# A change to a kernel

A Trainium2 kernel in raw Bass. Each change is traced through the code before it is run; then its result is given, and at the end why.

## The inputs

From the reference program:

~~~python
kernel_name = 'mk_seq_preln_d1_jaxref_r4_5c19c4'
~~~

The reference program's inputs, by name, type and shape:

~~~text
L0_attn_x: float32 [16, 512, 512]
L0_attn_Wq: float32 [256, 512]
L0_attn_Wk: float32 [256, 512]
L0_attn_Wv: float32 [512, 512]
L0_attn_Wog: float32 [512, 512]
L0_attn_Wig: float32 [8, 512]
L0_attn_big: float32 [8]
L0_attn_Wfg: float32 [8, 512]
L0_attn_bfg: float32 [8]
L0_attn_gamma: float32 [8, 64]
L0_attn_Wout: float32 [512, 512]
L0_ffn_w1: float32 [2048, 512]
L0_ffn_b1: float32 [2048]
L0_ffn_w2: float32 [512, 2048]
L0_ffn_b2: float32 [512]
~~~

## The kernel

This version passes the check below. Parts that the changes do not touch are left out, as marked.

~~~python
from contextlib import ExitStack
import concourse.bass as bass
from concourse import mybir
F32 = mybir.dt.float32
F16 = mybir.dt.float16
I32 = mybir.dt.int32
ALU = mybir.AluOpType
ACT = mybir.ActivationFunctionType
AX = mybir.AxisListType
P = 128
CAP = 15.0
MLSTM_EPS = 1e-6
# ... lines 13 to 28 left out
DVE_L, DVE_A = 3, 6 + 2 + 4 * 5 + 4 + 2
POOL_A = 4
def block_program(nc, x, Wq, Wk, Wv, Wog, Wig, big, Wfg, bfg, gamma, Wout, w1, b1, w2, b2, out):
    B, S, D = x.shape
    QK, DV_ALL = Wq.shape[0], Wv.shape[0]
    NH, DHV = gamma.shape
    DQ = QK // NH
    FF = w1.shape[0]
    T = S // P
    KD = D // P
    NF = FF // P
    HG = NH * DQ // P
    H4 = NH // HG
    VA = DHV + 1
    GATE_F = 32
    GROWS = GATE_F + NH
    ROW_C, ROW_EM, ROW_G = range(3)
    STACK = 2 * 32 + NH
    UNITS = FF * D // (P * D)
# ... lines 48 to 68 left out
    with ExitStack() as ctx:
# ... lines 70 to 73 left out
        def sem(name):
            return ctx.enter_context(nc.semaphore(name))
        wT = sb("wT", [P, 2, KD, 4 * D], F16)
        wgT = sb("wgT", [P, KD, 2, P // 2], F16)
        w1T = sb("w1T", [P, KD, FF], F16)
        w2T = sb("w2T", [P, NF, D], F16)
# ... lines 80 to 83 left out
        ident16 = sb("ident16", [P, P], F16)
        causal = sb("causal", [P, P])
        one = sb("one", [P, 1])
# ... lines 87 to 96 left out
        w12 = sb("w12", [P, 4, 2])
# ... lines 98 to 119 left out
        asums, thr, nthr = (w12[:, i, :] for i in (0, 2, 3))
        scratch = cst[:, :, :, :].rearrange("p c g n -> p (c g n)")
        ones, peaks, peak_col = scratch[:, 0:P], scratch[:, P:P + 7], scratch[:, P + 8:P + 9]
# ... lines 123 to 133 left out
        rows = gT[:, :, :, :].bitcast(F32).rearrange("p a n s -> p (a n s)").rearrange("p (n s) -> p n s", s=D)
        pa, pf = pb("pa"), pb("pf")
        psh = ctx.enter_context(nc.psum_tensor("psh", [P, H4, 512], F32))
        ps, ph = psh[:, 0:2, :], psh[:, 2:4, :]
        peak_rows, peak_all, totals = ph[:, 0, 0:P], ph[:, 1, 0:7], pf[:, 0, 0:2]
        s_wload = [sem(f"s_wload{g}") for g in range(5)]
        s_bias, s_small = sem("s_bias"), sem("s_small")
        s_w12 = [[sem(f"s_w{w}load{n}") for n in range(4)] for w in (1, 2)]
# ... lines 142 to 156 left out
        s_wfree = [sem(f"s_wfree{n}") for n in range(6)]
        s_abs = sem("s_abs")
# ... lines 159 to 170 stand in the diff
        res_loaded, res_last = sem("res_loaded"), sem("res_last")
        r_stored, w_stored = sem("r_stored"), sem("w_stored")
# ... lines 173 to 175 left out
        pa_fill, pf_fill, ps_fill, ph_fill = sem("pa_fill"), sem("pf_fill"), sem("ps_fill"), sem("ph_fill")
        pa_free = [sem("pa_free0"), sem("pa_free1")]
        pf_free = [sem("pf_free0"), sem("pf_free1")]
# ... lines 179 to 214 left out
        def pa_done(b, use):
            return pa_taken(b, use) + 1
        def x_index(b, k):
            return k if b == 0 else KD + X_PAIRS[k // 2] + k
        def ps_done(b, n):
            return at(b, PS_USES[n % 2], PS_USES[n % 2] - HG + n // H4 + 1)
        def in_ps(n):
            return n % H4 < 2
        def score_use(n):
            return U_S + 2 * (n // H4) + n % 2
# ... lines 225 to 232 stand in the diff
            return at(fb, PF_USES, pf_index(fb, use) + 1)
        def pf_taken(fb, use):
            return at(fb, PF, PF_SETUP + pf_index(fb, use) // 2)
        def pf_done(fb, use):
            return at(fb, PF, PF_SETUP + pf_index(fb, use) // 2 + 1)
        def tok(t):
            return slice(t * P, (t + 1) * P)
        HALVES = (slice(0, T // 2), slice(T // 2, T))
        RES_TILES = (slice(0, T // 2), slice(T // 2, T - 1), slice(T - 1, T))
# ... lines 242 to 250 left out
        USES_V, USE_GATE, USES_QK, USES_O, USES_OUT = range(4), 4, range(5, 9), range(9, 13), range(13, 17)
# ... lines 252 to 263 left out
                    x2T[:, :, :, :, :].bitcast(F32).rearrange("p a t k c -> p (a t k c)").rearrange("p (t d) -> p t d", d=D))[n]
        def tern(u):
# ... lines 266 to 273 stand in the diff
        block = ctx.enter_context(nc.Block())
        @block.sync
        def _(sp):
            sp.dma_start(xin[:, :, :], x[0].rearrange("(t p) d -> p t d", p=P)).then_inc(x_loaded, 16)
            for g, parts in enumerate(((Wv,), (Wq, Wk), (Wog,), (Wout,))):
                n = 0
                for w in parts:
                    k = w.shape[0] // P
                    sp.dma_start(group_rows(g)[:, n:n + k, :], w.rearrange("(n p) d -> p n d", p=P)).then_inc(s_wload[g], 16)
                    n += k
                if g == G_V:
                    sp.wait_ge(s_const, 1)
                    sp.dma_start(th[0:NH, :], Wig).then_inc(s_wload[4], 16)
                    sp.dma_start(th[GATE_F:GROWS, :], Wfg).then_inc(s_wload[4], 16)
                    sp.dma_start(gate_bias[0:NH, :], big.unsqueeze(1)).then_inc(s_bias, 16)
                    sp.dma_start(gate_bias[GATE_F:GROWS, :], bfg.unsqueeze(1)).then_inc(s_bias, 16)
# ... lines 290 to 294 left out
            for n in range(4):
                if n == 3:
                    load_w1(sp, G_OUT)
                sp.dma_start(early_w2(n), w2.rearrange("(n p) (c d) -> p n c d", p=P, d=D)[:, n, :, :]).then_inc(s_w2early[n], 16)
            def residual(b, tiles):
                if isinstance(b, int) and b == 0:
                    sp.wait_ge(ps_fill, PS_FILLS)
                    sp.wait_ge(pa_fill, pa_filled(b, score_use(NH - 1)))
                else:
                    sp.wait_ge(part2_ok, at(b - 1, 2, 2))
                sp.dma_start(xres[:, tiles, :], x[b].rearrange("(t p) d -> p t d", p=P)[:, tiles, :]
                             ).then_inc(res_last if tiles == RES_TILES[2] else res_loaded, 16)
            def gate_rows(b):
                sp.wait_ge(r_ok, at(b, 1, 1))
                sp.dma_start(gate_r[b], th[0:NH, :]).then_inc(r_stored, 16)
                sp.wait_ge(gate_act, at(b, 5, 4))
                sp.dma_start(gate_w[b], ge[:, 0:LATE]).then_inc(w_stored, 16)
# ... lines 312 to 317 stand in the diff
                                 .rearrange("p (h s) -> p h s", s=S)).then_inc(r_loaded[g], 16)
                sp.wait_ge(w_stored, at(b, 16, 16))
                for h in range(H4):
                    for g in range(HG):
                        sp.dma_start(qw[h * DQ:(h + 1) * DQ, g, :],
                                     gate_w[b, g * H4 + h, :].partition_broadcast(DQ)).then_inc(w_loaded, 16)
            def load_x(b):
                if b < B:
                    sp.dma_start(xin[:, :, :], x[b].rearrange("(t p) d -> p t d", p=P)).then_inc(x_loaded, 16)
# ... lines 327 to 330 left out
            def transpose_x(b):
                sp.wait_ge(part1_ok, at(b, 1, -1))
                load_x(b + 1)
                sp.wait_ge(pa_fill, pa_filled(b - 1, U_O + KD - 1))
                residual(b - 1, RES_TILES[1])
                sp.dma_start(xT[:, :, :, :, :].rearrange("p a t k c -> p (a t k) c"),
                             parts1.rearrange("p a t d -> p (a t d)"), transpose=True).then_inc(xT_loaded, 16)
            def store(fb, t, wait=True):
                if wait:
                    result_ready(fb, t)
                sp.dma_start(out[fb, tok(t), :], x1b[:, t, :]).then_inc(out_stored[t], 16)
# ... lines 342 to 352 stand in the diff
                    if j == T - 1:
                        residual(b, RES_TILES[2])
                    elif fb is not None:
                        store(fb, j, wait=False)
                    sp.dma_start(hoT[:, j, :, :, :].rearrange("p a k c -> p (a k) c"),
                                 head_parts[j % 2].rearrange("p a d -> p (a d)"),
                                 transpose=True).then_inc(hoT_loaded[j], 16)
                if fb is not None:
                    store(fb, T - 1)
# ... lines 362 to 374 stand in the diff
                transpose_x(b + 1)
                heads_out(b, b - 1)
            gate_rows(B - 1)
            transpose_x2(B - 2)
            residual(B - 1, RES_TILES[1])
# ... lines 380 to 382 left out
            for t in range(T):
                sp.wait_ge(out_stored[t], 16 * B)
        @block.gpsimd
        def _(pool):
# ... lines 387 to 400 left out
            nc.gpsimd.affine_select(out=causal[:, :], in_=causal[:, :], compare_op=ALU.is_ge, fill=MASKED,
                                    base=0, pattern=[[1, P]], channel_multiplier=-1).then_inc(s_pchain, 1)
            pool.wait_ge(s_pchain, 2)
            nc.gpsimd.tensor_copy(ident16[:, :], ident[:, :]).then_inc(s_ident, 1)
# ... lines 405 to 417 stand in the diff
                        pool.wait_ge(r_loaded[n // 2], at(b, 16, 16))
                    rows_of = dec[:, 2 * n:2 * n + 2, :].rearrange("p h (t s) -> p (h t) s", s=P)
                    nc.gpsimd.tensor_tensor(rows_of, rows_of,
                                            causal[:, :].unsqueeze(1).to_broadcast([P, 2 * T, P]),
                                            ALU.add).then_inc(masked, 1)
            def weigh_queries(b):
                pool.wait_ge(fcol_ok, at(b, 1, 1))
                pool.wait_ge(pa_free[(U_Q + 1) % 2], pa_done(b, U_Q + 1))
                pool.wait_ge(pa_free[U_Q % 2], pa_done(b, U_Q))
# ... lines 427 to 437 left out
            def residual_bias(b, t):
                use = U_Y + t
                pool.wait_ge(pa_free[use % 2], pa_done(b, use))
# ... lines 441 to 453 left out
            def sequence(b, ahead):
                first = isinstance(b, int) and b == 0
# ... lines 456 to 463 stand in the diff
                    gated_lo(b, j - 1)
                    head_norm(b, j)
                gated_lo(b, T - 1)
                for t in range(T):
                    if t == 1 and b + 2 < B:
# ... lines 469 to 476 left out
        def _(act):
# ... lines 478 to 492 left out
            def weights_hi(*uses):
# ... lines 494 to 511 left out
            def absolute_sums2(*quarters):
                for n in quarters:
                    act.wait_ge(s_w2early[n], 16)
                    nc.scalar.activation(early_w2(n), early_w2(n), ACT.Abs, accum_out=asum2[:, n:n + 1]).then_inc(s_abs, 1)
                    sums.next()
            def absolute_sums1(*pairs):
                for n in pairs:
                    act.wait_ge(s_w12[0][n // 2], 16)
                    act.wait_ge(s_abs, sums.n)
                    act.wait_ge(gate_act, 5)
# ... lines 522 to 547 stand in the diff
                    n = x_index(b, k)
                    act.wait_ge(pa_fill, n + 1)
                    nc.scalar.activation(xT[:, HI, :, k, :], by_tile(pa[:, n % 2, :]), ACT.Copy, scale=X_SCALE).then_inc(x_hi, 1)
# ... lines 551 to 557 stand in the diff
            def tokens2_hi(fb, half):
                act.wait_ge(xn2_ok, at(fb, T, half.stop))
                nc.scalar.activation(parts2[:, HI, half, :], xres[:, half, :], ACT.Copy, scale=X_SCALE).then_inc(part2_hi, 1)
            def gates(b, fb):
                def weights_between(*uses):
                    if isinstance(b, int) and b == 0:
                        weights_hi(*uses)
                def sums_between(n):
                    if isinstance(b, int) and b == 0:
# ... lines 567 to 577 stand in the diff
                act.wait_ge(gate_dve, at(b, 4, 2))
# ... lines 579 to 613 left out
            def sigmoids(b):
                for n in (U_O + 2, U_O + 3):
                    act.wait_ge(pa_free[n % 2], pa_done(b, n))
                nc.scalar.activation(sig[:, :, :], sig[:, :, :], ACT.Sigmoid).then_inc(sig_ok, 1)
# ... lines 618 to 627 left out
            def queries(b, *ns):
                if 0 in ns:
                    act.wait_ge(r_stored, at(b, 16, 16))
                    act.wait_ge(w_stored, at(b, 16, 16))
                for n in ns:
                    use = U_Q + n
                    act.wait_ge(pa_fill, pa_filled(b, use))
                    nc.scalar.activation(qT[:, n, :], pa[:, use % 2, :], ACT.Copy,
                                         scale=evac[:, W_GELU:W_GELU + 1]).then_inc(pa_free[use % 2], 1)
            def decay(b, first):
# ... lines 638 to 640 left out
                for h in (first, first + 1):
                    for j in range(T):
                        last = nc.scalar.activation(dec[:, h, tok(j)], dec[:, h, tok(j)], ACT.Exp,
                                                    bias=gtok[:, j, ROW_C, h:h + 1])
# ... lines 645 to 662 left out
            def squares(b, j):
                act.wait_ge(ph_free, at(b, PH_USES, U_H + j + 1))
                nc.scalar.activation(square, cent[j % 2].rearrange("p (a s) -> p a s", a=2), ACT.Square).then_inc(sq_ok, 1)
            def gated_hi(b, j):
                act.wait_ge(gated_ok, at(b, T, j + 1))
                if j >= 2:
                    act.wait_ge(hoT_loaded[j - 2], at(b, 16, 16))
                nc.scalar.activation(head_parts[j % 2][:, HI, :], cent[j % 2], ACT.Copy).then_inc(ho_hi, 1)
            def sequence(b, fb, ahead):
                run_f = fb is not None
# ... lines 673 to 675 left out
                if run_f:
                    keys(b, 1)
                    gate_columns(b)
# ... lines 679 to 699 stand in the diff
                output_gate(b, 1)
                decay(b, 4)
                decay(b, 6)
                output_gate(b, 2, 3)
# ... lines 704 to 744 stand in the diff
            split_hi(0, range(KD))
            weights_hi(*USES_V)
            weights_hi(USE_GATE)
            replace_rows(G_V)
            absolute_sums2(0)
# ... lines 750 to 754 left out
            act.wait_ge(gs_ok, at(B - 1, NF, 0))
# ... lines 756 to 758 left out
        def _(dve):
# ... lines 760 to 813 left out
            def weights_lo(*uses):
                for n in uses:
# ... lines 816 to 825 left out
                    nc.vector.scalar_tensor_tensor(lo, src, scale, hi, ALU.mult, ALU.subtract).then_inc(s_wfree[w_bank(n)], 1)
            def thresholds():
                dve.wait_ge(s_abs, 4 + UNITS // 2)
                nc.vector.tensor_reduce(asums[:, 0:1], asum1[:, :], AX.X, ALU.add)
                nc.vector.tensor_reduce(asums[:, 1:2], asum2[:, :], AX.X, ALU.add).then_inc(s_asum, 1)
                dve.wait_ge(s_allsum, 1)
# ... lines 832 to 860 stand in the diff
                nc.vector.tensor_tensor(dev[:, :], stats[:, :, 2], stats[:, :, 5], ALU.add).then_inc(order, 1)
# ... lines 862 to 878 left out
            def norm_apply(b):
                dve.wait_ge(rstd1_ok, at(b, 1, 1))
                for t in range(T):
                    nc.vector.tensor_scalar(xin[:, t, :], xin[:, t, :], mean[:, t:t + 1], rstd[:, t:t + 1],
                                            ALU.subtract, ALU.mult).then_inc(xn_ok, 1)
            def split_lo(b, ks):
                for k in ks:
                    n = x_index(b, k)
                    dve.wait_ge(x_hi, b * KD + k + 1)
                    nc.vector.scalar_tensor_tensor(xT[:, LO, :, k, :], by_tile(pa[:, n % 2, :]), X_SCALE, xT[:, HI, :, k, :],
                                                   ALU.mult, ALU.subtract).then_inc(pa_free[n % 2], 1)
# ... lines 890 to 1009 left out
            def gated(b, j):
                dve.wait_ge(hn_ok, at(b, T, j + 1))
                if j == 0:
                    dve.wait_ge(sig_ok, at(b, 1, 1))
                    dve.wait_ge(qw_ok, at(b, 1, 1))
                nc.vector.scalar_tensor_tensor(cent[j % 2], cent[j % 2], H_SCALE, sig[:, j, :],
                                               ALU.mult, ALU.mult).then_inc(gated_ok, 1)
# ... lines 1017 to 1049 left out
            def result(fb, t):
                use = U_F2 + t
                dve.wait_ge(pf_fill, pf_filled(fb, use))
                dve.wait_ge(x1b_ok, at(fb, T, t + 1))
                nc.vector.scalar_tensor_tensor(x1b[:, t, :], pf[:, use % 2, :], winv[:, W_GELU:W_GELU + 1], x1b[:, t, :],
                                               ALU.mult, ALU.add).then_inc(pf_free[use % 2], 1)
            def sequence(b, fb, ahead):
                ca = Chain(b, DVE_A)
                run_f = fb is not None
# ... lines 1059 to 1067 left out
                if not run_f:
                    weights_lo(*USES_O[2:4])
                split_parts(b, ca, U_K, kT[:, :, :], k_halves)
                split_parts(b, ca, U_Q, qT[:, :, :], q_halves)
                keys_first(b)
                keys_last(b)
# ... lines 1074 to 1080 stand in the diff
                            gelu_lo(fb, f, b if ahead else None)
                if run_f:
                    if ahead:
# ... lines 1084 to 1146 stand in the diff
            bounds(EARLY, 1)
            split_lo(0, (0, 1))
            scales(EARLY, 1)
            split_lo(0, (2, 3))
            weights_lo(*USES_V)
# ... lines 1152 to 1165 left out
        def _(pe):
            PARTS = ((HI, HI), (HI, LO), (LO, HI))
            def weights(*uses):
                for n in uses:
# ... lines 1170 to 1179 left out
                    for i in range(4):
                        if g is not None:
                            last = nc.tensor.transpose(bank[:, tok(i)], group_rows(g)[:, i, tok(k)], ident[:, :])
                        else:
                            last = nc.tensor.transpose(bank[:, i * GROWS:(i + 1) * GROWS], th[:, tok(i)],
                                                       ident[0:GROWS, 0:GROWS])
                    last.then_inc(s_wfill, 1)
            def maxima(sums, peak_count, step):
                pe.wait_ge(s_sums, sums)
                if peak_count:
                    pe.wait_ge(s_peak, peak_count)
                known = PEAK_COLS[step - 1]
                n = known.stop - known.start
                nc.tensor.transpose(peak_rows[0:n, :], peak[:, known], ident[:, :]).then_inc(s_rows, 1)
                pe.wait_ge(s_rowmax, step)
                nc.tensor.matmul(peak_all[:, 0:n], ones[0:n, :], peaks[0:n, 0:n], start=True, stop=True).then_inc(s_allmax, 1)
            def weight_sums():
                pe.wait_ge(s_asum, 1)
                nc.tensor.matmul(totals, ones, asums, start=True, stop=True).then_inc(s_allsum, 1)
# ... lines 1199 to 1222 stand in the diff
                    pe.wait_ge(pa_free[use % 2], count)
                return pa[:, use % 2, :]
            def take_pf(fb, use):
                pe.wait_ge(pf_free[use % 2], pf_taken(fb, use))
                return pf[:, use % 2, :]
# ... lines 1228 to 1230 left out
            def transposes(b, ks):
                for k in ks:
                    n = x_index(b, k)
                    bank = pa[:, n % 2, :]
                    if n >= 2:
                        pe.wait_ge(pa_free[n % 2], n // 2)
                    for t in range(T):
                        if k == 0:
                            pe.wait_ge(xn_ok, at(b, T, t + 1))
                        last = nc.tensor.transpose(bank[:, tok(t)], xin[:, t, tok(k)], ident[:, :])
                    last.then_inc(pa_fill, 1)
# ... lines 1242 to 1247 left out
            def gates(b):
                bank = take_pa(b, U_GATE)
                for k in range(KD):
                    for part in (HI, LO):
                        last = nc.tensor.matmul(bank, wgT[:, k, :, :].rearrange("p a r -> p (a r)"), xT[:, part, :, k, :],
                                                start=(k == 0 and part == HI), stop=(k == KD - 1 and part == LO))
                last.then_inc(pa_fill, 1)
            def features(b, use, col):
                bank = take_pa(b, use)
                for k in range(KD):
                    for n, (ws, xs) in enumerate(PARTS):
                        last = nc.tensor.matmul(bank, wT[:, ws, k, col:col + P], xT[:, xs, :, k, :],
# ... lines 1260 to 1353 left out
            def project(b, t):
                pe.wait_ge(hoT_loaded[t], at(b, 16, 16))
                tokens(b, U_Y + t, hoT[:, t, :, :, :], C_OUT)
            def transposes2(fb, ks):
                for k in ks:
                    bank = take_pf(fb, U_T2 + k)
                    for t in range(T):
                        if k == 0:
                            pe.wait_ge(xn2_ok, at(fb, T, t + 1))
                        last = nc.tensor.transpose(bank[:, tok(t)], xres[:, t, tok(k)], ident[:, :])
                    last.then_inc(pf_fill, 1)
            def up(fb, f):
                bank = take_pf(fb, U_F1 + f)
                for k in range(KD):
# ... lines 1368 to 1371 left out
                    for part in (HI, LO):
                        last = nc.tensor.matmul(bank, w1T[:, k, tok(f)], x2T[:, part, :, k, :],
                                                start=(k == 0 and part == HI), stop=(k == KD - 1 and part == LO))
                last.then_inc(pf_fill, 1)
            def down(fb, t, fs, b=None, j=None):
# ... lines 1377 to 1379 left out
                for f in fs:
                    if t == 0 and (f % 4 == 0 or f >= NF - 4):
                        pe.wait_ge(gs_ok, at(fb, NF, max(f + 1, min(f + 4, NF - 4))))
                    for part in (HI, LO):
                        last = nc.tensor.matmul(bank, gT[:, part, f, tok(t)], w2T[:, f, :],
# ... lines 1385 to 1391 left out
            def sequence(b, fb, ahead):
                def hidden(*fs):
                    if fb is not None:
                        for f in fs:
                            up(fb, f)
                def model(t, *quarters):
                    if fb is not None:
                        for q in quarters:
                            down(fb, t, QUARTERS[q])
                def chunk(j, t, q):
                    if fb is not None:
                        down(fb, t, QUARTERS[q], b, j)
                    else:
                        chunk_state(b, j)
                        for h in range(NH):
                            chunk_head(b, j, h)
                first = fb is None
                def prepare(*uses):
                    if first:
                        weights(*uses)
# ... lines 1412 to 1417 stand in the diff
                for t in range(T):
                    if t == 0:
                        tokens(b, U_V, xT[:, :, t, :, :], C_V)
                    else:
# ... lines 1422 to 1429 stand in the diff
                    weights_ready(*USES_QK)
                for n in range(HG):
                    features(b, U_K + n, C_QK + QK + n * P)
                    prepare(USES_O[n + 2])
# ... lines 1434 to 1436 left out
                if first:
                    weights_ready(*USES_O)
# ... lines 1439 to 1500 stand in the diff
            transposes(0, (0, 1))
            maxima(2, 0, 1)
            transposes(0, (2, 3))
            weights(USE_GATE)
# ... lines 1505 to 1530 left out
~~~

## The check

Each version is built for the chip and then run in the instruction-level simulator with its race detector on. The run must end, and the outputs must be finite and agree with the reference within bounds. A version can fail by a data race, a semaphore race, a deadlock, NaN or inf, wrong values, a read of memory that it has not written, or a refusal by the build. The simulator fills memory that was never written with NaN and refuses most reads of bytes that still belong to an earlier tile.

## Change 1, to the kernel above

~~~diff
--- before.py
+++ after.py
@@ -159,12 +159,10 @@
         s_asum = sem("s_asum")
         s_allsum = sem("s_allsum")
         s_thr = sem("s_thr")
-        s_low = [sem("s_low_pool"), sem("s_low_dve")]
+        s_low = sem("s_low")
         s_tern = sem("s_tern")
         s_ufill = sem("s_ufill")
         s_sign = sem("s_sign")
-        s_low2, s_tern2 = sem("s_low2"), sem("s_tern2")
-        s_ufill2 = sem("s_ufill2")
         xT_loaded, x2T_loaded = sem("xT_loaded"), sem("x2T_loaded")
         hoT_loaded = [sem(f"hoT_loaded{t}") for t in range(T)]
         x_loaded = sem("x_loaded")
@@ -225,8 +223,8 @@
         def score_bank(n):
             return ps[:, n % 2, :] if in_ps(n) else pa[:, score_use(n) % 2, :]
         PF = PF_USES // 2
-        PF_W1, PF_W2 = UNITS // 4, UNITS // 2
-        PF_SETUP = PF_W1 + PF_W2
+        PAIRS = UNITS // 2
+        PF_SETUP = 2 * PAIRS
         def pf_index(fb, use):
             return use + (KD if isinstance(fb, int) and fb == B - 1 else 0)
         def pf_filled(fb, use):
@@ -266,8 +264,8 @@
             return x2T[:, HI, u % 4, :, :].rearrange("p k c -> p (k c)")
         def low(u):
             return x2T[:, LO, u % 4, :, :].rearrange("p k c -> p (k c)")
-        def pair_bank(q):
-            return pf[:, q % 2, :].bitcast(F16).rearrange("p (u k c) -> p u k c", u=2, c=P)
+        def matrix(p):
+            return divmod(p, PAIRS)
         def load_w1(engine, n):
             engine.dma_start(rows[:, 4 * n:4 * n + 4, :],
                              w1.rearrange("(n p) d -> p n d", p=P)[:, 4 * n:4 * n + 4, :]).then_inc(s_w12[0][n], 16)
@@ -312,6 +310,8 @@
                 if not (isinstance(b, int) and b == 0):
                     sp.wait_ge(ph_fill, at(b, PH_USES, 0))
                 sp.wait_ge(r_stored, at(b, 16, 16))
+                if b == 0:
+                    sp.wait_ge(s_abs, 2)
                 for g in range(HG):
                     sp.dma_start(dec[:, g * H4:(g + 1) * H4, :],
                                  gate_r[b, g * H4:(g + 1) * H4, :].rearrange("h s -> (h s)").partition_broadcast(P)
@@ -342,11 +342,10 @@
             def result_ready(fb, t):
                 use = U_F2 + t
                 sp.wait_ge(pf_free[use % 2], pf_done(fb, use))
-            def heads_out(b, fb, transposed=None, load=None):
+            def heads_out(b, fb, *between):
                 for j in range(T):
-                    if load is not None and j == T - 2:
-                        transposed()
-                        load()
+                    if between:
+                        between[j]()
                     if fb is not None and j < T - 1:
                         result_ready(fb, j)
                     sp.wait_ge(ho_lo[j], at(b, 1, 1))
@@ -362,13 +361,21 @@
             sp.wait_ge(pa_fill, x_index(0, KD - 1) + 1)
             load_x(1)
             gate_rows(0)
-            for n in range(4):
-                sp.wait_ge(s_tern, 4 * (n + 1))
+            def second_weights(n):
+                sp.wait_ge(s_sign, 2 * n + 2)
+                sp.wait_ge(s_tern, 2 * n + 2)
                 sp.dma_start(rows[:, 4 * n:4 * n + 4, :],
                              w2.rearrange("(n p) (c d) -> p n c d", p=P, d=D)[:, n, :, :]).then_inc(s_w12[1][n], 16)
-            residual(0, RES_TILES[0])
-            residual(0, RES_TILES[1])
-            heads_out(0, None, lambda: sp.wait_ge(pa_fill, x_index(1, KD - 1) + 1), lambda: load_x(2))
+            def second_sequence():
+                second_weights(3)
+                sp.wait_ge(pa_fill, x_index(1, KD - 1) + 1)
+                load_x(2)
+            def first_residuals():
+                second_weights(0)
+                residual(0, RES_TILES[0])
+                residual(0, RES_TILES[1])
+                second_weights(1)
+            heads_out(0, None, first_residuals, lambda: second_weights(2), second_sequence, lambda: None)
             for b in range(1, B - 1):
                 gate_rows(b)
                 transpose_x2(b - 1)
@@ -405,13 +412,6 @@
             def layer_norm(b):
                 pool.wait_ge(var1, at(b, 1, 1))
                 nc.gpsimd.tensor_tensor(rstd[:, :], ve[:, :], half[:, 0:T], ALU.pow).then_inc(rstd1_ok, 1)
-            def ternary_low():
-                for u in range(0, UNITS, 2):
-                    if u == 0:
-                        pool.wait_ge(s_thr, 1)
-                    if u >= 4:
-                        pool.wait_ge(s_tern, u - 3)
-                    nc.gpsimd.tensor_scalar(low(u), rows[:, u, :], nthr[:, 0:1], None, ALU.is_le).then_inc(s_low[0], 1)
             def decay(b):
                 for n in range(NH // 2):
                     if n % 2 == 0:
@@ -456,8 +456,6 @@
                 if first:
                     layer_norm(b + 1)
                 decay(b)
-                if first:
-                    ternary_low()
                 weigh_queries(b)
                 head_norm(b, 0)
                 for j in range(1, T):
@@ -522,26 +520,24 @@
                     nc.scalar.activation(g32[:, :, :], rows[:, 2 * n:2 * n + 2, :], ACT.Abs,
                                          accum_out=asum1[:, n:n + 1]).then_inc(s_abs, 1)
                     sums.next()
+            def signs(*pairs):
+                for p in pairs:
+                    m, q = matrix(p)
+                    act.wait_ge(s_w12[m][q // 2], 16)
+                    if p >= 2:
+                        act.wait_ge(s_ufill, p - 1)
+                    nc.scalar.activation(tern(2 * q), rows[:, 2 * q, :], ACT.Sign, bias=nthr[:, m:m + 1])
+                    nc.scalar.activation(low(2 * q), rows[:, 2 * q, :], ACT.Sign, bias=thr[:, m:m + 1]).then_inc(s_sign, 1)
             def ternary_out(*pairs):
-                for q in pairs:
-                    act.wait_ge(s_ufill, q + 1)
-                    nc.scalar.activation(w1T[:, :, 2 * q * P:(2 * q + 2) * P].rearrange("p k (u c) -> p u k c", c=P),
-                                         pair_bank(q), ACT.Copy).then_inc(pf_free[q % 2], 1)
-            def signs(*pairs):
-                for q in pairs:
-                    act.wait_ge(s_w12[1][q // 2], 16)
-                    if q < 2:
-                        act.wait_ge(s_ufill, UNITS // 2)
-                    else:
-                        act.wait_ge(s_ufill2, q - 1)
-                    nc.scalar.activation(tern(2 * q), rows[:, 2 * q, :], ACT.Sign, bias=nthr[:, 1:2])
-                    nc.scalar.activation(low(2 * q), rows[:, 2 * q, :], ACT.Sign, bias=thr[:, 1:2]).then_inc(s_sign, 1)
-            def ternary2_out(*pairs):
-                for q in pairs:
-                    act.wait_ge(s_ufill2, q + 1)
+                for p in pairs:
+                    m, q = matrix(p)
+                    act.wait_ge(s_ufill, p + 1)
                     for u in (2 * q, 2 * q + 1):
-                        nc.scalar.activation(w2T[:, 4 * (u % 4):4 * (u % 4) + 4, tok(u // 4)],
-                                             pf[:, u % 2, :].rearrange("p (k c) -> p k c", c=P),
+                        if m == 0:
+                            place = w1T[:, :, tok(u)]
+                        else:
+                            place = w2T[:, 4 * (u % 4):4 * (u % 4) + 4, tok(u // 4)]
+                        nc.scalar.activation(place, pf[:, u % 2, :].rearrange("p (k c) -> p k c", c=P),
                                              ACT.Sign).then_inc(pf_free[u % 2], 1)
             def split_hi(b, ks):
                 for k in ks:
@@ -551,7 +547,7 @@
             def tokens_hi(b):
                 act.wait_ge(xn_ok, at(b, T, T))
                 if b == 2:
-                    act.wait_ge(s_tern2, UNITS // 2)
+                    act.wait_ge(s_tern, 2 * PAIRS)
                 else:
                     act.wait_ge(pf_fill, pf_filled(b - 3, U_F2 + T - 1))
                 nc.scalar.activation(parts1[:, HI, :, :], xin[:, :, :], ACT.Copy, scale=X_SCALE).then_inc(part1_hi, 1)
@@ -567,11 +563,10 @@
                         absolute_sums2(n)
                 act.wait_ge(pa_fill, pa_filled(b, U_GATE))
                 nc.scalar.activation(th, pa[P // 2:P // 2 + GROWS, U_GATE % 2, :], ACT.Copy).then_inc(gate_lo, 1)
-                sums_between(1)
                 act.wait_ge(pa_free[U_GATE % 2], pa_done(b, U_GATE))
                 nc.scalar.activation(th, th, ACT.Tanh, bias=gate_bias[:, 0:1],
                                      scale=evac[0:GROWS, W_GATE:W_GATE + 1]).then_inc(tanh_ok, 1)
-                sums_between(2)
+                sums_between(1)
                 value(b, 0)
                 act.wait_ge(gate_dve, at(b, 4, 1))
                 nc.scalar.activation(ge, ge, ACT.Exp).then_inc(gate_act, 1)
@@ -679,21 +674,20 @@
                     queries(b, 0, 1)
                 else:
                     weights_hi(*USES_O[0:2])
-                    absolute_sums1(6, 7)
-                    absolute_sums2(3)
+                    absolute_sums2(2)
                     keys(b, 0)
                     replace_rows(G_QK)
                     weights_hi(USES_O[2])
-                    absolute_sums1(0)
+                    absolute_sums2(3)
                     weights_hi(USES_O[3])
                     keys(b, 1)
                     replace_rows(G_O)
+                    absolute_sums1(6, 7)
                     gate_columns(b)
+                    absolute_sums1(0)
+                    queries(b, 0)
                     absolute_sums1(1)
-                    queries(b, 0)
-                    absolute_sums1(2)
                     queries(b, 1)
-                    absolute_sums1(3, 4, 5)
                 decay(b, 0)
                 output_gate(b, 0)
                 decay(b, 2)
@@ -704,41 +698,50 @@
                 if run_f:
                     for f in range(NF):
                         gelu(fb, f)
+                    squares(b, 0)
+                    sigmoids(b)
+                    squares(b, 1)
+                    gated_hi(b, 0)
+                    squares(b, 2)
+                    gated_hi(b, 1)
+                    squares(b, 3)
+                    gated_hi(b, 2)
+                    gated_hi(b, 3)
                 else:
-                    ternary_out(*range(UNITS // 2))
-                def between(make=(), use=(), out=()):
-                    if not run_f:
-                        ternary2_out(*use)
-                        signs(*make)
-                        weights_hi(*out)
-                def split_next(*ks):
-                    if not run_f:
-                        split_hi(b + 1, ks)
-                between((0, 1))
-                between((2,), (0,))
-                between((), (1,))
-                if not run_f:
+                    absolute_sums1(2, 3, 4, 5)
+                    signs(0, 1)
+                    squares(b, 0)
                     sigmoids(b)
-                squares(b, 0)
-                if run_f:
-                    sigmoids(b)
-                between(out=USES_OUT[0:2])
-                split_next(0, 1)
-                between((3,))
-                squares(b, 1)
-                gated_hi(b, 0)
-                between((), (2,), USES_OUT[2:4])
-                squares(b, 2)
-                gated_hi(b, 1)
-                split_next(2, 3)
-                between((4,))
-                squares(b, 3)
-                gated_hi(b, 2)
-                between((5,), (3,))
-                gated_hi(b, 3)
-                between((6,), (4,))
-                between((7,), (5,))
-                between((), (6, 7))
+                    ternary_out(0)
+                    signs(2)
+                    ternary_out(1)
+                    signs(3)
+                    weights_hi(*USES_OUT[0:2])
+                    squares(b, 1)
+                    gated_hi(b, 0)
+                    ternary_out(2)
+                    signs(4)
+                    ternary_out(3)
+                    signs(5)
+                    split_hi(b + 1, (0, 1))
+                    weights_hi(*USES_OUT[2:4])
+                    squares(b, 2)
+                    gated_hi(b, 1)
+                    ternary_out(4)
+                    signs(6)
+                    ternary_out(5)
+                    signs(7)
+                    split_hi(b + 1, (2, 3))
+                    squares(b, 3)
+                    gated_hi(b, 2)
+                    ternary_out(6)
+                    signs(8)
+                    ternary_out(7)
+                    gated_hi(b, 3)
+                    for p in range(9, 2 * PAIRS):
+                        signs(p)
+                        ternary_out(p - 1)
+                    ternary_out(2 * PAIRS - 1)
             sum_squares(G_V)
             sum_squares(None)
             sum_squares(G_QK)
@@ -832,29 +835,17 @@
                 setup_step(nc.vector.tensor_scalar(thr, totals, 1.0 / (FF * D), 0.7, ALU.mult, ALU.mult))
                 nc.vector.tensor_scalar(nthr, thr, -1.0, None, ALU.mult).then_inc(s_thr, 1)
                 dve.wait_ge(s_thr, 1)
-            def ternary(*units):
-                for u in units:
-                    by_pool = u % 2 == 0
-                    if not by_pool:
-                        if u >= 4:
-                            dve.wait_ge(s_tern, u - 3)
-                        nc.vector.tensor_scalar(low(u), rows[:, u, :], nthr[:, 0:1], None, ALU.is_le).then_inc(s_low[1], 1)
-                    dve.wait_ge(s_low[u % 2], u // 2 + 1)
-                    if u >= 4:
-                        dve.wait_ge(s_ufill, u // 2 - 1)
-                    nc.vector.scalar_tensor_tensor(tern(u), rows[:, u, :], thr[:, 0:1], low(u), ALU.is_ge,
+            def ternary(*pairs):
+                for p in pairs:
+                    m, q = matrix(p)
+                    u = 2 * q + 1
+                    dve.wait_ge(s_w12[m][q // 2], 16)
+                    if p >= 2:
+                        dve.wait_ge(s_ufill, p - 1)
+                    nc.vector.tensor_scalar(low(u), rows[:, u, :], nthr[:, m:m + 1], None, ALU.is_le).then_inc(s_low, 1)
+                    dve.wait_ge(s_low, p + 1)
+                    nc.vector.scalar_tensor_tensor(tern(u), rows[:, u, :], thr[:, m:m + 1], low(u), ALU.is_ge,
                                                    ALU.subtract).then_inc(s_tern, 1)
-            def ternary2(q):
-                u = 2 * q + 1
-                dve.wait_ge(s_w12[1][q // 2], 16)
-                if q >= 2:
-                    dve.wait_ge(s_ufill2, q - 1)
-                else:
-                    dve.wait_ge(s_ufill, UNITS // 2)
-                nc.vector.tensor_scalar(low(u), rows[:, u, :], nthr[:, 1:2], None, ALU.is_le).then_inc(s_low2, 1)
-                dve.wait_ge(s_low2, q + 1)
-                nc.vector.scalar_tensor_tensor(tern(u), rows[:, u, :], thr[:, 1:2], low(u), ALU.is_ge,
-                                               ALU.subtract).then_inc(s_tern2, 1)
             def mean_var(stats, order, ch):
                 nc.vector.tensor_tensor(mean[:, :], stats[:, :, 1], stats[:, :, 4], ALU.add)
                 nc.vector.tensor_tensor(dif[:, :], stats[:, :, 1], stats[:, :, 4], ALU.subtract)
@@ -1074,7 +1065,6 @@
                 chunk_decay(b)
                 if not run_f:
                     norm_apply(b + 1)
-                    thresholds()
                 def hidden(*fs):
                     if run_f:
                         for f in fs:
@@ -1084,63 +1074,66 @@
                         tokens_lo(b + 1)
                     hidden(0, 1)
                 for n in range(NH):
-                    if not run_f:
-                        ternary(2 * n, 2 * n + 1)
                     weigh(b, n)
                     if n > 0:
                         hidden(1 + n)
                     if n == 4:
                         state(b, 0)
                 hidden(1 + NH)
-                def between(q, *uses):
-                    if not run_f:
-                        ternary2(q)
-                        weights_lo(*uses)
-                def split_next(*ks):
-                    if not run_f:
-                        split_lo(b + 1, ks)
-                between(0)
                 state(b, 1)
                 hidden(10, 11, 12)
-                between(1)
                 state(b, 2)
                 hidden(13, 14, 15)
-                def done(t):
-                    if run_f:
-                        result(fb, t)
                 def next_stats(*tiles):
                     if b + 2 < B:
                         norm_stats(b + 2, *tiles)
-                head_stats(b, 0, ca)
-                done(0)
                 if run_f:
+                    head_stats(b, 0, ca)
+                    result(fb, 0)
                     next_stats(0)
-                between(2, *USES_OUT[0:2])
-                head_stats(b, 1, ca)
-                if run_f:
+                    head_stats(b, 1, ca)
                     next_stats(1)
-                split_next(0, 1)
-                between(3, *USES_OUT[2:4])
-                head_stats(b, 2, ca)
-                done(1)
-                if run_f:
+                    head_stats(b, 2, ca)
+                    result(fb, 1)
                     next_stats(2)
-                split_next(2, 3)
-                head_stats(b, 3, ca)
-                done(2)
-                next_stats(*(range(3, T) if run_f else range(T)))
-                gated(b, 3)
-                between(4)
-                between(5)
-                residual(b, 0, ca)
-                between(6)
-                residual(b, 1, ca)
-                if b + 2 < B:
+                    head_stats(b, 3, ca)
+                    result(fb, 2)
+                    next_stats(3)
+                    gated(b, 3)
+                    residual(b, 0, ca)
+                    residual(b, 1, ca)
+                    if b + 2 < B:
+                        norm_apply(b + 2)
+                    residual(b, 2, ca)
+                    result(fb, 3)
+                    residual(b, 3, ca)
+                else:
+                    thresholds()
+                    ternary(0, 1)
+                    head_stats(b, 0, ca)
+                    ternary(2, 3)
+                    weights_lo(*USES_OUT[0:2])
+                    head_stats(b, 1, ca)
+                    ternary(4, 5)
+                    split_lo(b + 1, (0, 1))
+                    weights_lo(*USES_OUT[2:4])
+                    head_stats(b, 2, ca)
+                    ternary(6, 7)
+                    split_lo(b + 1, (2, 3))
+                    head_stats(b, 3, ca)
+                    ternary(8)
+                    gated(b, 3)
+                    ternary(9)
+                    next_stats(*range(T))
+                    ternary(10)
+                    residual(b, 0, ca)
+                    ternary(11, 12)
+                    residual(b, 1, ca)
                     norm_apply(b + 2)
-                between(7)
-                residual(b, 2, ca)
-                done(3)
-                residual(b, 3, ca)
+                    ternary(13, 14)
+                    residual(b, 2, ca)
+                    ternary(15)
+                    residual(b, 3, ca)
                 assert ca.n == DVE_A, ca.n
             norm_stats(0, *range(T))
             norm_apply(0)
@@ -1199,24 +1192,19 @@
             def weights_ready(*uses):
                 for n in uses:
                     pe.wait_ge(s_wfree[w_bank(n)], w_taken(n) + 1)
-            def ternary_transpose(q):
-                pe.wait_ge(s_tern, 2 * q + 2)
-                if q >= 2:
-                    pe.wait_ge(pf_free[q % 2], q // 2)
-                for i in range(2):
+            def ternary_transpose(*pairs):
+                for p in pairs:
+                    q = p % PAIRS
+                    pe.wait_ge(s_sign, p + 1)
+                    pe.wait_ge(s_tern, p + 1)
+                    if p > 0:
+                        for n in range(2):
+                            pe.wait_ge(pf_free[n], p)
                     for k in range(KD):
-                        last = nc.tensor.transpose(pair_bank(q)[:, i, k, :], tern(2 * q + i)[:, tok(k)], ident16[:, :])
-                last.then_inc(s_ufill, 1)
-            def ternary2_transpose(q):
-                pe.wait_ge(s_sign, q + 1)
-                pe.wait_ge(s_tern2, q + 1)
-                for n in range(2):
-                    pe.wait_ge(pf_free[n], PF_W1 + q)
-                for k in range(KD):
-                    nc.tensor.matmul(pf[:, 0, tok(k)], tern(2 * q)[:, tok(k)], ident16[:, :], start=True, stop=False)
-                    nc.tensor.matmul(pf[:, 0, tok(k)], low(2 * q)[:, tok(k)], ident16[:, :], start=False, stop=True)
-                    last = nc.tensor.matmul(pf[:, 1, tok(k)], tern(2 * q + 1)[:, tok(k)], ident16[:, :], start=True, stop=True)
-                last.then_inc(s_ufill2, 1)
+                        nc.tensor.matmul(pf[:, 0, tok(k)], tern(2 * q)[:, tok(k)], ident16[:, :], start=True, stop=False)
+                        nc.tensor.matmul(pf[:, 0, tok(k)], low(2 * q)[:, tok(k)], ident16[:, :], start=False, stop=True)
+                        last = nc.tensor.matmul(pf[:, 1, tok(k)], tern(2 * q + 1)[:, tok(k)], ident16[:, :], start=True, stop=True)
+                    last.then_inc(s_ufill, 1)
             def take_pa(b, use):
                 count = pa_taken(b, use)
                 if not (isinstance(count, int) and count == 0):
@@ -1412,6 +1400,8 @@
                 if first:
                     weights_ready(USE_GATE)
                 gates(b)
+                if first:
+                    maxima(3, 1, 2)
                 prepare(*USES_QK[0:2])
                 if first:
                     weights_ready(*USES_V)
@@ -1422,8 +1412,6 @@
                         if first and t == 2:
                             pe.wait_ge(s_bound, 2)
                         late_values(b, t)
-                    if first and t == 0:
-                        maxima(3, 1, 2)
                     prepare(*USES_QK[t + 2:t + 3])
                 prepare(*USES_O[0:2])
                 if first:
@@ -1439,62 +1427,69 @@
                 key_tokens_all(b)
                 for n in range(T):
                     tokens(b, U_O + n, xT[:, :, n, :, :], C_O)
-                    if first and n == 1:
-                        weight_sums()
                 outer(b, 0)
-                hidden(0, 1)
-                for n in range(NH):
-                    if n % H4 == 0:
-                        scores(b, n // H4)
-                    if first:
-                        ternary_transpose(n)
-                    hidden(2 + n)
-                def between(q, *uses):
-                    if first:
-                        ternary2_transpose(q)
-                        if uses:
-                            for n in (x_index(b + 1, 0), x_index(b + 1, 1)):
-                                pe.wait_ge(pa_free[n % 2], n // 2 + 1)
-                        weights(*uses)
-                def transpose_next(*ks):
-                    if first:
-                        weights_ready(*(USES_OUT[k] for k in ks))
-                        transposes(b + 1, ks)
-                outer(b, 1)
-                hidden(10, 11, 12)
-                between(0)
-                outer(b, 2)
-                hidden(13, 14, 15)
-                between(1)
-                model(0, 0)
-                chunk(0, 0, 1)
+                def next_weights(*ks):
+                    if ks[0] == 0:
+                        for n in (score_use(NH - 2), score_use(NH - 1)):
+                            pe.wait_ge(pa_free[n % 2], pa_done(b, n))
+                    else:
+                        for n in (x_index(b + 1, 0), x_index(b + 1, 1)):
+                            pe.wait_ge(pa_free[n % 2], n // 2 + 1)
+                    weights(*(USES_OUT[k] for k in ks))
+                def next_transposes(*ks):
+                    weights_ready(*(USES_OUT[k] for k in ks))
+                    transposes(b + 1, ks)
                 if first:
-                    for n in (score_use(NH - 2), score_use(NH - 1)):
-                        pe.wait_ge(pa_free[n % 2], pa_done(b, n))
-                prepare(*USES_OUT[0:2])
-                transpose_next(0, 1)
-                model(0, 2, 3)
-                chunk(1, 1, 0)
-                model(1, 1, 2)
-                between(2, *USES_OUT[2:4])
-                chunk(2, 1, 3)
-                transpose_next(2, 3)
-                model(2, 0, 1)
-                chunk(3, 2, 2)
-                model(2, 3)
-                between(3)
-                if first:
-                    weights_ready(*USES_OUT)
-                project(b, 0)
-                model(3, 0, 1)
-                between(4)
-                project(b, 1)
-                model(3, 2, 3)
-                between(5)
-                project(b, 2)
-                between(6)
-                between(7)
-                project(b, 3)
+                    scores(b, 0)
+                    scores(b, 1)
+                    outer(b, 1)
+                    outer(b, 2)
+                    chunk(0, 0, 0)
+                    weight_sums()
+                    ternary_transpose(0, 1)
+                    chunk(1, 0, 0)
+                    ternary_transpose(2, 3)
+                    next_weights(0, 1)
+                    chunk(2, 0, 0)
+                    ternary_transpose(4, 5)
+                    next_transposes(0, 1)
+                    next_weights(2, 3)
+                    chunk(3, 0, 0)
+                    ternary_transpose(6, 7)
+                    next_transposes(2, 3)
+                    ternary_transpose(8, 9, 10)
+                    project(b, 0)
+                    ternary_transpose(11, 12)
+                    project(b, 1)
+                    ternary_transpose(13, 14)
+                    project(b, 2)
+                    ternary_transpose(15)
+                    project(b, 3)
+                else:
+                    hidden(0, 1)
+                    scores(b, 0)
+                    hidden(2, 3, 4, 5)
+                    scores(b, 1)
+                    hidden(6, 7, 8, 9)
+                    outer(b, 1)
+                    hidden(10, 11, 12)
+                    outer(b, 2)
+                    hidden(13, 14, 15)
+                    model(0, 0)
+                    chunk(0, 0, 1)
+                    model(0, 2, 3)
+                    chunk(1, 1, 0)
+                    model(1, 1, 2)
+                    chunk(2, 1, 3)
+                    model(2, 0, 1)
+                    chunk(3, 2, 2)
+                    model(2, 3)
+                    project(b, 0)
+                    model(3, 0, 1)
+                    project(b, 1)
+                    model(3, 2, 3)
+                    project(b, 2)
+                    project(b, 3)
                 if ahead:
                     x_ready(b + 1)
             weights(*USES_V)
~~~

### Trace

1. Hunks in diff order.
- Semaphores: `s_low` becomes one semaphore; `s_low2`, `s_tern2`, `s_ufill2` go.
- Constants: `PAIRS = UNITS // 2`, `PF_SETUP = 2 * PAIRS`; `pair_bank` is replaced by `matrix(p)`.
- Sync: `s_abs >= 2` before the `dec` broadcast of batch 0; `heads_out` takes four callbacks; `second_weights(n)` waits on `s_sign` and `s_tern`.
- GpSimd: `ternary_low`, with its `s_thr` wait, is removed together with its call.
- ScalarE: `signs` and `ternary_out` now cover both matrices; `tokens_hi` waits on `s_tern`; absolute sums move later; the first-batch tail is written out.
- VectorE: `ternary(*pairs)` makes odd units of both matrices; `thresholds()` moves after the chunk work; the tail is rewritten.
- TensorE: one `ternary_transpose` through `pf`; `maxima(3, 1, 2)` moves to just after `gates(b)`; `weight_sums()` moves after `chunk(0, 0, 0)`.

2. Counts. `UNITS = FF * D // (P * D)` is FF/128. The callers use pairs 0 to 15, so PAIRS = 8 and UNITS = 16. `matrix(0)` = (0,0), `matrix(7)` = (0,7), `matrix(8)` = (1,0), `matrix(15)` = (1,7).
Old setup frees were 4 + 8 = 12 per bank. Now `ternary_out` increments each `pf_free[u % 2]` once per pair, 16 per bank, which equals `PF_SETUP`. The constant closes.

3. The `pf` banks. `pe.wait_ge(pf_free[n], p)` for p = 1 needs the evacuation of pair 0 from both banks; p = 15 needs 15. Each pair therefore reuses both banks only after both copies finish.
Each `k` in bank 0 runs `start=True, stop=False`, then `start=False, stop=True`, before the next `k`. The next `first_mm` clears bits but not data, as the Trainium skill's PSUM page says, and the finished columns receive no further addition. The sum of two signs lies in -2 to 2, and the final `Sign` gives the ternary value. Bank 1 holds `is_ge` minus `is_le`, also ternary. This closes.

4. The slots. `tern(u)` and `low(u)` use `u % 4`. Pair 0 uses slots 0 and 1, pair 1 uses 2 and 3, pair 2 uses 0 and 1 again and waits `s_ufill >= 1`. Pair 8 uses slots 0 and 1, last used by pair 6, and waits `s_ufill >= 7`, which covers pairs 0 to 6. Pair 15 waits 14, covering pair 13. Both writers carry the same wait `p - 1`. This closes.
`s_low` has one incrementer, VectorE, and the wait is `p + 1`: 1, 9 and 16 at p = 0, 8 and 15. No second engine can meet it.

5. The reload of `rows`. `second_weights(0)` waits `s_sign >= 2` and `s_tern >= 2`, so pairs 0 and 1 (rows 0 to 3) are consumed on both engines. For n = 3 both reach 8, covering rows 12 to 15. `signs(8)` then waits `s_w12[1][0]`, and `ternary(8)` does likewise. The reload is ordered.

6. Does Sync's new order close a cycle? The second callback needs pairs 4 and 5 before the transpose of head 1. On ScalarE `signs(5)` precedes `split_hi(b + 1, (0, 1))` and `gated_hi(b, 1)`. The third callback needs pair 7 and the input transposes; `signs(7)` and `split_hi(b + 1, (2, 3))` both stand before `gated_hi(b, 2)`, which is the first instruction needing `hoT_loaded[0]`. The callback for head 0 needs pairs 0 to 3, and `signs(3)` stands before `squares(b, 1)`. No cycle shows here.

7. The threshold operands. `thr` and `nthr` are `w12[:, 2, :]` and `w12[:, 3, :]`. Their printed writers are `setup_step(nc.vector.tensor_scalar(thr, totals, ...))` and `nc.vector.tensor_scalar(nthr, thr, -1.0, ...).then_inc(s_thr, 1)` in `thresholds`.
New readers are ScalarE: `nc.scalar.activation(tern(2 * q), rows[:, 2 * q, :], ACT.Sign, bias=nthr[:, m:m + 1])` and its partner with `bias=thr[:, m:m + 1]`. Which wait orders them after the writes?
For p = 0, `signs` issues only `act.wait_ge(s_w12[0][0], 16)`; the `s_ufill` wait is skipped because p < 2. For p = 1 it is the same wait, since q // 2 = 0. `s_w12[0][0]` is a weight-load completion and says nothing about `thresholds`.

8. Does something earlier on ScalarE order them? The preceding call is `absolute_sums1(2, 3, 4, 5)`. `thresholds` itself begins with `dve.wait_ge(s_abs, 4 + UNITS // 2)`, that is 12. The increments are four from `absolute_sums2` and eight from `absolute_sums1`, and the last four belong to this call. So no earlier ScalarE wait can already imply that thresholds were written: the writer depends on the instructions standing directly before `signs(0, 1)`.
After the twelfth increment the chain is VectorE reductions, `s_asum`, TensorE `weight_sums`, `s_allsum`, then the writes to `thr` and `nthr`. ScalarE waits on none of it. The step ends with an unordered read and write of the same SBUF bytes.

9. Why the old code was ordered: GpSimd had `pool.wait_ge(s_thr, 1)` at u = 0, and old `signs` waited `s_ufill >= UNITS // 2` for q < 2, which came after units compared with the thresholds. Both went. VectorE keeps `dve.wait_ge(s_thr, 1)` in `thresholds`, which covers its own `ternary`, but not ScalarE. In the new chain `s_ufill >= 1`, at pair 2 or in `ternary_out(0)`, implies thresholds, but both stand after `signs(0, 1)`.

10. Remaining places. `tokens_hi` at b = 2 waits `s_tern >= 16`, the final pair; VectorE's own reads of those rows are over. `maxima(3, 1, 2)` now blocks TensorE until `s_rowmax` reaches 2; the VectorE lines that raise it are left out, so a cycle there cannot be judged. The body deciding which memory `g32` shares is left out as well. `weight_sums` writes `pf[:, 0, 0:2]`; `ternary_transpose(0)` waits `s_tern >= 1`, which follows VectorE's read of `totals`, so that reuse is ordered.

11. Forecast. The missing `s_thr` ordering before `signs(0, 1)` is certain on every schedule, because the writer needs ScalarE's immediately preceding sums and then a trip through two other engines. ScalarE would read stale or unwritten threshold bytes, so NaN or wrong signs could follow. The underlying fault, and the one a race detector should name first, is the unordered SBUF access to `thr`/`nthr` between ScalarE and VectorE. The version is expected to fail by a data race.

Verdict before the run: it fails with a data race (chance of passing: 4 in 100).

### Result

The version read memory that it had not written, or went out of bounds.

~~~text
RuntimeError: Attempt to read data for sbuf tensor w12 (id: 28) accessed memory that's uninitialized
~~~

## Trying a fix

Steps 7 to 9 found it: `w12` holds `thr` and `nthr`, read by `signs(0, 1)` without `s_thr`; ScalarE needs that wait. Step 6 missed a cycle: `weights_hi(*USES_OUT[0:2])` needs `next_weights(0, 1)`, behind pair 3, which needs `ternary_out(2)`, standing later. Both `split_hi` calls repeat it.

~~~diff
--- before.py
+++ after.py
@@ -525,4 +525,6 @@
                     m, q = matrix(p)
                     act.wait_ge(s_w12[m][q // 2], 16)
+                    if p == 0:
+                        act.wait_ge(s_thr, 1)
                     if p >= 2:
                         act.wait_ge(s_ufill, p - 1)
@@ -717,23 +719,23 @@
                     ternary_out(1)
                     signs(3)
+                    ternary_out(2)
                     weights_hi(*USES_OUT[0:2])
                     squares(b, 1)
                     gated_hi(b, 0)
-                    ternary_out(2)
                     signs(4)
                     ternary_out(3)
                     signs(5)
+                    ternary_out(4)
                     split_hi(b + 1, (0, 1))
                     weights_hi(*USES_OUT[2:4])
                     squares(b, 2)
                     gated_hi(b, 1)
-                    ternary_out(4)
                     signs(6)
                     ternary_out(5)
                     signs(7)
+                    ternary_out(6)
                     split_hi(b + 1, (2, 3))
                     squares(b, 3)
                     gated_hi(b, 2)
-                    ternary_out(6)
                     signs(8)
                     ternary_out(7)
~~~

`s_thr` reaches 1 after both threshold writes, and its producers need only the sums that ScalarE has already issued. With `ternary_out(2)`, `(4)` and `(6)` moved ahead, pairs 3, 5 and 7 get their banks before ScalarE waits for the weights or input transposes queued behind them. Each moved copy needs only the preceding pair's transposes, already reachable. The remaining risk lies in left-out bodies: memory shared with `g32`, and waits inside `head_stats` and the chunk functions. Chance of passing: 66 in 100.

The patched version gave wrong values.

~~~text
output 0 (16, 512, 512): relative error 1.250e+00 (under 2e-2 is asked for); farthest at (3, 372, 431): 3191.932373046875 for 519.3153686523438
~~~

### A second try, on top of the first

The first try's faults are gone: the run ends, `w12` is written before its reads, and a third fault they hid shows, a relative error of 1.250e+00 against 2e-2. `weight_sums` multiplies `asums` by `ones`, and `ones` is `scratch[:, 0:P]`, a view of `cst`. The change moved `weight_sums()` from before `outer(b, 0)` to after `chunk(0, 0, 0)`. By then the `state` calls have likely overwritten `cst`; their bodies are left out. The totals, both thresholds and the ternary weights are then wrong, with every access ordered. The sums now end too late for the old place, so fresh ones are needed. `low(0)` has room: VectorE can fill it after `s_abs` 12, and `signs(0)` overwrites it only after `s_thr`.

~~~diff
--- before.py
+++ after.py
@@ -265,4 +265,6 @@
         def low(u):
             return x2T[:, LO, u % 4, :, :].rearrange("p k c -> p (k c)")
+        def sum_ones():
+            return x2T[:, LO, 0, :, :].bitcast(F32).rearrange("p k c -> p (k c)")[:, 0:P]
         def matrix(p):
             return divmod(p, PAIRS)
@@ -832,4 +834,5 @@
             def thresholds():
                 dve.wait_ge(s_abs, 4 + UNITS // 2)
+                nc.vector.memset(sum_ones(), 1.0)
                 nc.vector.tensor_reduce(asums[:, 0:1], asum1[:, :], AX.X, ALU.add)
                 nc.vector.tensor_reduce(asums[:, 1:2], asum2[:, :], AX.X, ALU.add).then_inc(s_asum, 1)
@@ -1191,5 +1194,5 @@
             def weight_sums():
                 pe.wait_ge(s_asum, 1)
-                nc.tensor.matmul(totals, ones, asums, start=True, stop=True).then_inc(s_allsum, 1)
+                nc.tensor.matmul(totals, sum_ones(), asums, start=True, stop=True).then_inc(s_allsum, 1)
             def weights_ready(*uses):
                 for n in uses:
~~~

The ones are written after all absolute sums, before the reductions that raise `s_asum`, and read by TensorE before `s_allsum`; the next writer of those bytes follows `s_thr`, so each access is ordered. Slot 0 of `x2T` holds 256 fp32 values per partition and 128 are used. No wait is added, so no new cycle. What remains is a further aliasing in left-out code, such as `g32`, or a refusal of the bitcast view. Chance of passing: 83 in 100.

The patched version passed the check.

The run shows that the patches together cure the faults; the patched version was not run on a chip. Fresh ones cure the wrong values, at the cost of one `memset`. That `state` overwrites `cst` was a guess at left-out lines. The three `ternary_out` moves were never tested alone, and no run showed their cycle. The wait inside `weights_hi` is left out too, so the first of the three cycles rests on left-out lines; the two at `split_hi` can be read from printed ones. "need only the sums" is false: `weight_sums()` also waits behind `chunk(0, 0, 0)` on TensorE.

## Why change 1 failed

The check refuses a read of unwritten memory. Before the change, ScalarE's `s_ufill >= UNITS // 2` wait stood behind compared units, and GpSimd waited `s_thr` itself. A chip could be harmed too: the Trainium skill's architecture overview says that engines run in parallel and synchronize only through semaphores, so stale biases could give wrong ternary weights.

For the wrong values the rule is that ordered accesses do not keep a shared buffer's contents.

The trace in hindsight. Step 11 went wrong in naming the class: "the one a race detector should name first, is the unordered SBUF access". Step 8 had already shown that the write depends on the sum issued directly before the read, and step 11 itself called the missing order "certain on every schedule". With no earlier printed writer of `thr` or `nthr`, the read comes first and finds memory never written, which the check lists as a failure of its own.

Step 6 ended with "No cycle shows here" because it compared ScalarE's order with Sync's callbacks but not with TensorE's list. The printed lines hold a cycle: `split_hi(b + 1, (0, 1))` waits for transposes that stand behind pair 5, pair 5 waits for `ternary_out(4)`, and that copy stood after `split_hi`. The patched version moves it ahead.

Step 10 looked at `weight_sums` for its output in `pf`, not for its operand `ones`, a view of `scratch`, that is of `cst`, although the call had moved after `chunk(0, 0, 0)`. The printed lines do not show the overwrite, but that alias and the move were enough to raise the question.

To carry over. When a change gives a computed operand a new reading engine, or drops the wait that covered the read, find the wait on that engine that follows the write, directly or through other engines. If the write depends on work issued just before the read and nothing wrote those bytes earlier, expect a read of unwritten memory rather than a race report. When a call moves, check that its inputs in shared scratch still hold their values there, and compare the orders of all the engines that wait on one another.
